# A change to a kernel

A Trainium2 kernel in raw Bass. Each change is traced through the code before it is run; then its result is given, and at the end why.

## The inputs

From the reference program:

~~~python
kernel_name = 'mk_conv_preact_d2_conv_nchw256_0340c3'
~~~

The reference program's inputs, by name, type and shape:

~~~text
x: float32 [8, 256, 128, 128]
L0_conv_w1: float32 [64, 256]
L0_conv_b1: float32 [64]
L0_conv_wd: float32 [64, 1, 3, 3]
L0_conv_bd: float32 [64]
L0_conv_w2: float32 [144, 64]
L0_conv_b2: float32 [144]
L1_conv_Wq: float32 [256, 256]
L1_conv_bq: float32 [256]
L1_conv_Wk: float32 [256, 256]
L1_conv_bk: float32 [256]
L1_conv_Wv: float32 [256, 256]
L1_conv_bv: float32 [256]
~~~

## The kernel

This version passes the check below. Parts that the changes do not touch are left out, as marked.

~~~python
from contextlib import ExitStack
import concourse.bass as bass
from concourse import mybir
F32 = mybir.dt.float32
BF16 = mybir.dt.bfloat16
FP16 = mybir.dt.float16
I32 = mybir.dt.int32
ALU = mybir.AluOpType
ACT = mybir.ActivationFunctionType
P = 128
IMAGES, CH, ROWS, COLS = 8, 256, 128, 128
HALVES = CH // P
PIX = ROWS * COLS
TAPS = 9
KW = 3
GROUPS = 16
GC = CH // GROUPS
CR = 64
ROW_W = (KW + 1) * KW * GROUPS
NW = ROW_W - GROUPS
LOAD_W = (6 * GROUPS, 8 * GROUPS, 6 * GROUPS)
LOAD_AT = (0, 6 * GROUPS, 14 * GROUPS)
BR = 4
NB = ROWS // BR
TAIL = 3
LOADS = ((NB - TAIL + 1) // 2, (NB - TAIL) // 2)
BP = BR * COLS
PADW = COLS + 2
RING = 8
ROWT = CH
ARENA = RING * ROWT + BR * TAPS * CH
FILLS = BR * HALVES // 4
PAIRS = ROWS // 2
HEADS = 8
GN_EPS = 1e-5
KSUM_EPS = 1e-6
EXPONENT = 0x7F800000
TINY = 1e-30
W_RANGE = 512.0
BIAS_ROWS = 96
EDGES = 3
NUM_COLS = P + 4
def two_block_kernel(nc, x, w1t, b1, wd, bd, w2t, b2, wk, bk, wq_in, wv_in, bq, bv, inside_in, turns_in, gmean_in, headmask_in, out,
# ... lines 44 to 46 left out
    with ExitStack() as ctx:
        def sb(name, shape, dt=F32):
            return ctx.enter_context(nc.sbuf_tensor(name, shape, dt))
        def sem(name):
            return ctx.enter_context(nc.semaphore(name))
        X = sb("X", [P, HALVES, PIX])
        w1_s = sb("w1_s", [P, HALVES, P])
# ... lines 54 to 62 left out
        ident = turns[:, 1, :]
# ... lines 64 to 83 left out
        xn = sb("xn", [P, 2, HALVES, BR, COLS])
        y = sb("y", [P, 2, KW, PADW])
        y_last = sb("y_last", [CR, COLS])
# ... lines 87 to 101 left out
        def piece(n):
            at[0] += n
            return arena[:, at[0] - n:at[0]]
# ... lines 105 to 107 left out
        XO = CH + 1
# ... lines 109 to 136 left out
        ps = ctx.enter_context(nc.psum_tensor("ps", [P, 8, 512], F32))
        XT_BANK, W_BANK, INV_BANK = 0, 4, 6
        Y_BANK, Y2_BANK = 2, 3
        KZ_BANK, KT_BANK, KX_BANK = 0, 2, 4
        QZ_BANK, NUM_BANK, OUT_BANK = 0, 2, 6
        GN_BANK = 0
        FOLD_BANK = 6
# ... lines 144 to 154 left out
        xn_ready = sem("xn_ready")
# ... lines 156 to 158 left out
        y_mm = sem("y_mm")
        y_halo = sem("y_halo")
        y_evac = sem("y_evac")
        y2_mm = sem("y2_mm")
        y2_evac = sem("y2_evac")
        xt_mm = sem("xt_mm")
# ... lines 165 to 199 left out
        N_CONST = 15
        block = ctx.enter_context(nc.Block())
        def images(eng, image):
            with eng.Fori(0, IMAGES - 1) as i:
                image(i, False)
            image(IMAGES - 1, True)
        def both_blocks(eng, involution, attention):
            involution(0)
            with eng.Fori(0, IMAGES - 1) as i:
                attention(i, False)
                involution(i + 1)
            attention(IMAGES - 1, True)
        def block_steps(eng, step):
            for s in range(-2, 2):
                step(s, s % 2)
            with eng.Fori(1, NB // 2 - 2) as j:
                step(2 * j, 0)
                step(2 * j + 1, 1)
            for s in range(NB - 4, NB):
                step(s, s % 2)
        def ahead(s, n):
            return not isinstance(s, int) or 0 <= s + n < NB
        def first(s, n):
            return isinstance(s, int) and s < n
        @block.sync
        def _(sp):
# ... lines 226 to 231 left out
            def load(i, t, par):
                sp.dma_start(X[:, :, bass.ds(t * BP, BP)], x_v[i, :, :, bass.ds(t * BP, BP)]).then_inc(x_loaded[par], 16)
# ... lines 234 to 245 left out
            sp.dma_start(wq_store, wq_parts).then_inc(wq_stored, 16)
            def image(i, last):
                def store_parts(u, t, half, par):
                    sp.wait_ge(xs_ready, PAIRS * i + u + 1)
                    sp.dma_start(x_store[:, bass.ds(t, 1), :, :, half * 2 * COLS:(half + 1) * 2 * COLS].rearrange("p t n h m -> p (t n) h m"),
                                 x_parts[:, par, :, :, :]).then_inc(parts_stored[par], 16)
                def load_parts(t, par):
                    for n in range(2):
                        sp.dma_start(q_parts[par][n], x_store[:, bass.ds(t, 1), n, :, :].rearrange("p t h m -> p (t h) m")).then_inc(q_loaded[par], 16)
                def load_later(t, par):
                    sp.wait_ge(qz_mm, 2 * (NB * i + t - 1))
                    load_parts(t, par)
                def store(t, par):
                    sp.wait_ge(out_ready, NB * i + t + 1)
                    sp.dma_start(out_v[i, :, :, bass.ds(t * BP, BP)], X[:, :, bass.ds(t * BP, BP)]).then_inc(out_stored[par], 16)
                def next_load(t_half, par):
                    if not last:
                        sp.wait_ge(out_stored[par], 16 * (NB // 2 * i + t_half + 1))
                        sp.wait_ge(x_loaded[par], 16 * (LOADS[par] * (i + 1) + t_half))
                        load(i + 1, 2 * t_half + par, par)
# ... lines 266 to 297 left out
                def place_tail(t):
                    if not last:
                        sp.wait_ge(out_stored[t % 2], 16 * (NB // 2 * i + t // 2 + 1))
                        sp.dma_start(X[:, :, t * BP:(t + 1) * BP], tail[:, t - (NB - TAIL), :, :]).then_inc(x_placed, 16)
                store(NB - 2, 0)
                if not last:
                    sp.wait_ge(tail_loaded, 16 * TAIL * (i + 1))
                place_tail(NB - 3)
# ... lines 306 to 312 left out
        def _(pool):
            def involution(i):
                def add_products(s, par, r):
                    row = BR * s + r
                    pool.wait_ge(mult_two, ROWS * i + row + 1)
                    if not (first(s, 1) and r < 2):
                        pool.wait_ge(inv_ready, ROWS * i + row - 1)
                    ins = nc.gpsimd.tensor_tensor(sums[:, r % 2, :, :], prod[:, r, 0:KW, :], prod[:, r, 2 * KW:TAPS, :], ALU.add)
                    ins.then_inc(sum_two, 1)
                    pool.wait_ge(mult_done, ROWS * i + row + 1)
                    pool.wait_ge(sum_two, ROWS * i + row + 1)
                    nc.gpsimd.tensor_tensor(sums[:, r % 2, 0, :], sums[:, r % 2, 0, :], prod[:, r, KW, :],
                                            ALU.add).then_inc(sum_done, 1)
                def add_block(s, par):
                    for r in range(BR):
                        add_products(s, par, r)
                add_block(0, 0)
                add_block(1, 1)
                with pool.Fori(1, NB // 2 - 1) as j:
                    add_block(2 * j, 0)
                    add_block(2 * j + 1, 1)
                add_block(NB - 2, 0)
                add_block(NB - 1, 1)
            def attention(i, last):
                def q_sum(t, par):
                    for h in range(HALVES):
                        pool.wait_ge(qz_read, 2 * (NB * i + t) + h + 1)
                        pool.wait_ge(ql_ready, 2 * (NB * i + t) + h + 1)
                        nc.gpsimd.tensor_tensor(q_sb[:, par, h, :], q_sb[:, par, h, :], q_act[:, par, h, :],
                                                ALU.add).then_inc(q_ready, 1)
                q_sum(0, 0)
                q_sum(1, 1)
                with pool.Fori(1, NB // 2) as j:
                    q_sum(2 * j, 0)
                    q_sum(2 * j + 1, 1)
            pool.wait_ge(wq_stored, 16)
            both_blocks(pool, involution, attention)
        @block.scalar
        def _(act):
            def gn_guess(n):
                act.wait_ge(gn_in, 3 * n + 3)
                nc.scalar.activation(gn_ln[:, :], gn_var[:, :], ACT.Ln)
                act.drain()
                nc.scalar.activation(gn_r0[:, :], gn_ln[:, :], ACT.Exp, scale=-0.5).then_inc(gn_root, 1)
            def normalise(i, b, par):
                if not first(b, 2):
                    act.wait_ge(xt_mm, FILLS * (NB * i + b - 1))
                for h in range(HALVES):
                    ins = nc.scalar.activation(
                        xn[:, par, h, :, :].rearrange("p r c -> p (r c)"), X[:, h, bass.ds(b * BP, BP)],
                        ACT.Identity, bias=gn_shift[:, h:h + 1], scale=gn_rstd[:, h:h + 1])
                ins.then_inc(xn_ready, 1)
            def y_out(i, b, par):
                act.wait_ge(y_mm, NB * i + b + 1)
                yp = ps[:, Y_BANK, 0:2 * COLS].rearrange("p (r c) -> p r c", r=2)
                def put(lo, dst, src):
                    return nc.scalar.activation(dst, src, ACT.Identity, bias=b1_s[lo:lo + CR, :])
                if first(b, 1):
                    nc.scalar.activation(y[0:CR, par, 0, 1:1 + COLS], ident[0:CR, :], ACT.Identity, scale=0.0)
                else:
                    put(CR, y[CR:P, 1 - par, 2:3, 1:1 + COLS], yp[CR:P, 0:1, :]).then_inc(y_halo, 1)
                    nc.scalar.copy(y[0:CR, par, 0, 1:1 + COLS], y_last[:, :])
                put(CR, y[CR:P, par, 0:2, 1:1 + COLS], yp[CR:P, :, :])
                put(0, y[0:CR, par, 1:3, 1:1 + COLS], yp[0:CR, :, :])
                if not (isinstance(b, int) and b == 0):
                    act.drain()
                put(0, y_last[:, :], yp[0:CR, 1, :]).then_inc(y_evac, 1)
                if isinstance(b, int) and b == NB - 1:
                    nc.scalar.activation(y[CR:P, par, 2, 1:1 + COLS], ident[CR:P, :], ACT.Identity, scale=0.0).then_inc(y_halo, 1)
            def y2_out(i, b, par):
                act.wait_ge(y2_mm, NB * i + b + 1)
                nc.scalar.activation(y2[:, par, :, 1:1 + COLS], ps[:, Y2_BANK, 0:2 * COLS].rearrange("p (r c) -> p r c", r=2),
                                     ACT.Identity, bias=bd_s[:, :]).then_inc(y2_evac, 1)
            def xt_out(i, b, par, f):
                if not first(b, 2):
                    act.wait_ge(mult_done, ROWS * i + BR * b - 5 + 2 * f)
                if first(b, 1) and f == 0:
                    act.wait_ge(ring_clear, i + 1)
                act.wait_ge(xt_mm, FILLS * (NB * i + b) + f + 1)
                r = par * BR + 2 * f
                nc.scalar.copy(ring[:, r:r + 2, :].rearrange("p r c -> p (r c)"), ps[:, XT_BANK + f, :]).then_inc(xt_evac, 1)
            def add_mean(i, s, pair):
                q = 2 * s + pair
                act.wait_ge(inv_ready, ROWS * i + 2 * q + 2)
                for h in range(HALVES):
                    ins = nc.scalar.activation(X[:, h, bass.ds(q * 2 * COLS, 2 * COLS)], ps[:, INV_BANK + pair, h * 2 * COLS:(h + 1) * 2 * COLS],
                                               ACT.Identity, bias=gn_mean[:, h:h + 1], accum_out=x1_lines[:, h, bass.ds(q, 1)])
                ins.then_inc(x1_done, 1)
            def sum_x1(i, b):
                act.wait_ge(x1_done, PAIRS * i + 2 * b + 2)
                for h in range(HALVES):
                    ins = nc.scalar.activation(unread[:, :], X[:, h, bass.ds(b * BP, BP)], ACT.Square, bias=gn_neg[:, h:h + 1],
                                               accum_out=x1_squares[:, h, bass.ds(b, 1)])
                    if h == 0:
                        act.drain()
                ins.then_inc(x1_summed, 1)
            def softplus_log(dst, z, scale=1.0):
                nc.scalar.activation(dst, z, ACT.Abs, scale=scale)
                act.drain()
                nc.scalar.activation(dst, dst, ACT.Exp, scale=-1.0)
                act.drain()
                return nc.scalar.activation(dst, dst, ACT.Ln, bias=1.0)
            nc.scalar.preload_act_table_set("natural_log_exp_and_others")
            act.wait_ge(init_done, 1)
            gn_guess(0)
            def involution(i):
                act.wait_ge(gn_ready, 2 * i + 1)
                normalise(i, 0, 0)
                normalise(i, 1, 1)
                def step(s, par):
                    if isinstance(s, int) and s == 1:
                        act.wait_ge(x_placed, 16 * TAIL * (i + 1))
                    starts = isinstance(s, int) and s < 0
                    if not starts and not first(s, 1):
                        add_mean(i, s - 1, 1)
                    if ahead(s, 2):
                        y_out(i, s + 2, par)
                    if isinstance(s, int) and s == -2:
                        xt_out(i, 0, 0, 0)
                        xt_out(i, 0, 0, 1)
                    if ahead(s, 1) and not starts:
                        xt_out(i, s + 1, 1 - par, 0)
                    if ahead(s, 1):
                        y2_out(i, s + 1, 1 - par)
                    if not starts:
                        add_mean(i, s, 0)
                    if ahead(s, 1) and not starts:
                        xt_out(i, s + 1, 1 - par, 1)
                    if ahead(s, 3) and not (isinstance(s, int) and s == -2):
                        normalise(i, s + 3, 1 - par)
                    if not starts and not first(s, 1):
                        act.drain()
                        sum_x1(i, s - 1)
                block_steps(act, step)
                act.drain()
            def attention(i, last):
                sum_x1(i, NB - 1)
                gn_guess(2 * i + 1)
                def k_pair(u, par):
                    act.wait_ge(kz_biased, PAIRS * i + u + 1)
                    if not first(u, 2):
                        act.wait_ge(k_ready, PAIRS * i + u - 1)
                    softplus_log(k_act[:, par, :], k_sb[:, par, :, :].rearrange("p t m -> p (t m)")).then_inc(kl_ready, 1)
                    act.wait_ge(kt_mm, PAIRS * i + u + 1)
                    if not first(u, 2):
                        act.wait_ge(kx_done, PAIRS * i + u - 1)
                    nc.scalar.copy(xt_sb[:, par, :, 0:CH], ps[:, KT_BANK + par, :].rearrange("p (t m) -> p t m", t=2)
                                   ).then_inc(kt_evac, 1)
# ... lines 461 to 465 left out
                def q_log(t, par):
                    if not first(t, 2):
                        act.wait_ge(q_ready, 2 * (NB * i + t) - 2)
                    for h in range(HALVES):
                        act.wait_ge(qz_mm, 2 * (NB * i + t) + h + 1)
                        z = ps[:, QZ_BANK + h, :]
                        nc.scalar.activation(q_act[:, par, h, :], z, ACT.Abs, scale=w_scale[:, 3:4], bias=bq_s[:, h:h + 1])
                        if first(t, 1) and h == 0:
                            act.wait_ge(kx_done, PAIRS * (i + 1))
                        if not first(t, 2) and h == 0:
                            act.wait_ge(num_mm, NB * i + t - 1)
                        nc.scalar.activation(q_sb[:, par, h, :], z, ACT.Relu, scale=w_scale[:, 3:4],
# ... lines 478 to 484 left out
                q_log(0, 0)
                if not last:
                    act.wait_ge(fold_in, 3 * i + 3)
                    for par in range(2):
# ... lines 489 to 491 left out
                        act.dma_start(tail[:, k, :, :], x_v[i + 1, :, :, t * BP:(t + 1) * BP]).then_inc(tail_loaded, 16)
                q_log(1, 1)
                with act.Fori(1, NB // 2) as j:
                    q_log(2 * j, 0)
                    q_log(2 * j + 1, 1)
                if not last:
                    gn_guess(2 * i + 2)
            both_blocks(act, involution, attention)
        @block.vector
        def _(dve):
            def stat(t):
                for h in range(HALVES):
                    nc.vector.bn_stats(stats[:, h, bass.ds(t, 1), :], X[:, h, bass.ds(t * BP, BP)])
            def stat_loaded(n, t, t_half, par):
                dve.wait_ge(x_loaded[par], 16 * (LOADS[par] * n + t_half + 1))
                stat(t)
            def groupnorm_start():
                dve.drain()
                for h in range(HALVES):
                    ins = nc.vector.bn_aggr(mean_var[:, h, :], stats[:, h, :, :].rearrange("p t s -> p (t s)"))
                ins.then_inc(gn_in, 1)
            def groupnorm_end(n, first_wait=None, second_wait=None):
                if first_wait is not None:
                    first_wait()
                dve.wait_ge(gn_mm, 2 * n + 1)
                means = ps[:, GN_BANK, 0:4].rearrange("p (h s) -> p h s", h=2)
                nc.vector.tensor_copy(gn_mean[:, :], means[:, :, 0])
                nc.vector.tensor_copy(gn_avg[:, :], means[:, :, 1])
                dve.drain()
                nc.vector.tensor_tensor(gn_dev[:, :], mean_var[:, :, 0], gn_mean[:, :], ALU.subtract)
                dve.drain()
                nc.vector.tensor_tensor(gn_dev[:, :], gn_dev[:, :], gn_dev[:, :], ALU.mult).then_inc(gn_in, 1)
                if second_wait is not None:
                    second_wait()
                dve.wait_ge(gn_mm, 2 * n + 2)
                nc.vector.scalar_tensor_tensor(gn_var[:, :], ps[:, GN_BANK, 4:6], GN_EPS, gn_avg[:, :],
                                               ALU.add, ALU.add).then_inc(gn_in, 1)
                groupnorm_root(n)
                nc.vector.reciprocal(gn_std[:, :], gn_rstd[:, :]).then_inc(std_in, 1)
            def groupnorm_x1(n):
                nc.vector.tensor_reduce(x1_tot[:, 0, :], x1_lines, mybir.AxisListType.X, ALU.add)
                nc.vector.tensor_reduce(x1_tot[:, 1, :], x1_squares, mybir.AxisListType.X, ALU.add).then_inc(gn_in, 2)
                dve.wait_ge(gn_mm, 2 * n + 2)
                far, square = ps[:, GN_BANK, 0:2], ps[:, GN_BANK, 2:4]
                nc.vector.scalar_tensor_tensor(gn_dev[:, :], far, 1.0 / PIX, gn_mean[:, :], ALU.mult, ALU.subtract)
                nc.vector.tensor_scalar(gn_avg[:, :], square, 1.0 / PIX, GN_EPS, ALU.mult, ALU.add)
                dve.drain()
                nc.vector.tensor_tensor(gn_mean[:, :], gn_mean[:, :], gn_dev[:, :], ALU.add)
                nc.vector.tensor_tensor(gn_dev[:, :], gn_dev[:, :], gn_dev[:, :], ALU.mult)
                dve.drain()
                nc.vector.tensor_tensor(gn_var[:, :], gn_avg[:, :], gn_dev[:, :], ALU.subtract).then_inc(gn_in, 1)
                groupnorm_root(n)
            def groupnorm_root(n):
                nc.vector.tensor_scalar(gn_neg[:, :], gn_mean[:, :], -1.0, None, ALU.mult)
                dve.wait_ge(gn_root, n + 1)
                nc.vector.tensor_tensor(gn_t[:, :], gn_r0[:, :], gn_r0[:, :], ALU.mult)
                dve.drain()
                nc.vector.scalar_tensor_tensor(gn_t[:, :], gn_t[:, :], -0.5, gn_var[:, :], ALU.mult, ALU.mult)
                dve.drain()
                nc.vector.scalar_tensor_tensor(gn_rstd[:, :], gn_t[:, :], 1.5, gn_r0[:, :], ALU.add, ALU.mult)
                dve.drain()
                nc.vector.tensor_tensor(gn_shift[:, :], gn_neg[:, :], gn_rstd[:, :], ALU.mult).then_inc(gn_ready, 1)
            def centre(row):
                return row[:, 4 * GROUPS:4 * GROUPS + GROUPS * (TAPS - 2)].rearrange("p (a g) -> p a g", g=GROUPS)[:, 0:TAPS - 2:TAPS - 3, :]
            def centre_parts(i):
                rest = place[0:1, 0:2 * GROUPS].rearrange("p (a g) -> p a g", a=2)
                mid = place[0:1, 2 * GROUPS:3 * GROUPS].bitcast(BF16).rearrange("p (a g) -> p a g", a=2)
                dve.wait_ge(std_mm, i + 1)
                nc.vector.tensor_tensor(rest, ps[0:1, W_BANK + 1, 0:2 * GROUPS].rearrange("p (g a) -> p a g", a=2), b2_mid[:, :, :], ALU.add)
                dve.drain()
                nc.vector.tensor_copy(centre(b2_parts[0:1, :]), rest)
                dve.drain()
                nc.vector.tensor_tensor(rest, rest, centre(b2_parts[0:1, :]), ALU.subtract)
                dve.drain()
                nc.vector.tensor_copy(mid, rest)
                dve.drain()
# ... lines 568 to 590 left out
            dve.drain()
            for half in range(2):
                lane = slice(half * CR, (half + 1) * CR)
                for e in range(2):
                    for o in range(2):
                        kh = 2 * e + half - o
                        if not 0 <= kh < KW:
                            continue
                        for kw in range(KW):
                            nc.vector.tensor_scalar(wdiag[lane, e, kw, o * CR:(o + 1) * CR], ident[lane, lane],
                                                    wd_s[lane, kh * KW + kw:kh * KW + kw + 1], None, ALU.mult)
            nc.vector.tensor_copy(b2_mid[:, :, :], centre(b2_row[0:1, :]))
            in_parts(b2_parts, b2_row[:, :], NW, EDGES).then_inc(init_done, 1)
            nc.vector.tensor_reduce(w_max[:, 0:1], wk_raw.rearrange("p h m -> p (h m)"), mybir.AxisListType.X, ALU.max,
                                    apply_absolute_value=True)
            nc.vector.tensor_reduce(w_max[:, 1:2], wq_raw.rearrange("p h m -> p (h m)"), mybir.AxisListType.X, ALU.max,
                                    apply_absolute_value=True).then_inc(w_max_in, 1)
            dve.wait_ge(w_max_mm, 1)
            nc.vector.tensor_reduce(w_pow[:, 0:2], ps[0:1, GN_BANK, 0:2 * P].rearrange("p (s n) -> p s n", s=2), mybir.AxisListType.X, ALU.max)
            dve.drain()
            nc.vector.tensor_scalar(w_pow[:, 0:2], w_pow[:, 0:2], TINY, None, ALU.max)
            dve.drain()
            nc.vector.tensor_scalar(w_pow[:, 0:2].bitcast(I32), w_pow[:, 0:2].bitcast(I32), EXPONENT, None, ALU.bitwise_and)
            dve.drain()
            nc.vector.tensor_scalar(w_pow[:, 2:4], w_pow[:, 0:2], 1.0 / W_RANGE, None, ALU.mult)
# ... lines 616 to 636 left out
            groupnorm_end(0)
            def involution(i):
                def products(s, par, r):
                    row = BR * s + r
                    dve.wait_ge(w_ready, PAIRS * i + 2 * s + r // 2 + 1)
                    if not first(s, 1):
                        dve.wait_ge(sum_done, ROWS * i + row - 3)
                        dve.wait_ge(last_used, ROWS * i + row - 3)
                    weight = ps[:, W_BANK + r // 2, 0:2 * ROW_W].rearrange("p (r h k g) -> p r h k g", r=2, h=KW + 1, k=KW)
                    taps = prod[:, r, :, :].rearrange("p (h k) n -> p h k n", h=KW)
                    def multiply(rows, kws, places):
                        n, m = len(range(KW)[rows]), len(range(KW)[kws])
                        return nc.vector.tensor_tensor(
                            taps[:, rows, kws, :].rearrange("p h k (g c) -> p h k g c", c=GC),
                            weight[:, r % 2, rows, kws, :].unsqueeze(4).to_broadcast([P, n, m, GROUPS, GC]),
                            places.unsqueeze(2).to_broadcast([P, n, m, CH]).rearrange("p h k (g c) -> p h k g c", c=GC), ALU.mult)
                    if first(s, 1) and r == 0:
                        dve.wait_ge(xt_evac, FILLS * NB * i + 1)
                    if r % 2 == 1 and not (isinstance(s, int) and s == NB - 1 and r == BR - 1):
                        dve.wait_ge(xt_evac, FILLS * (NB * i + s) + r // 2 + 2)
                    here = BR * par + r
                    above, below = (here - 1) % RING, (here + 1) % RING
                    if above < below:
                        multiply(slice(0, KW, 2), slice(0, KW), ring[:, above:below + 1:2, :]).then_inc(mult_two, 1)
                    else:
                        multiply(slice(0, 1), slice(0, KW), ring[:, above:above + 1, :])
                        multiply(slice(2, KW), slice(0, KW), ring[:, below:below + 1, :]).then_inc(mult_two, 1)
                    if r % 2 == 0:
                        if not first(s, 1):
                            dve.wait_ge(last_used, ROWS * i + row - 2)
                        for o in range(2):
                            nc.vector.tensor_tensor(
                                prod[:, r + o, KW + 1, :].rearrange("p (g a c) -> p g a c", g=GROUPS, a=2),
                                weight[:, o, 1:KW + 1:2, 1, :].rearrange("p a g -> p g a").unsqueeze(3).to_broadcast([P, GROUPS, 2, GC // 2]),
                                ring[:, here + o, :].rearrange("p (g a c) -> p g a c", g=GROUPS, a=2), ALU.mult)
                    multiply(slice(1, 2), slice(0, KW, 2), ring[:, here:here + 1, :]).then_inc(mult_done, 1)
                def step(s, par):
                    if not ahead(s, 0):
                        return
                    products(s, par, 0)
                    products(s, par, 1)
                    products(s, par, 2)
                    if isinstance(s, int) and s == NB - 1:
                        nc.vector.memset(xt[:, 0:ROWT], 0.0)
                        dve.drain()
                    products(s, par, 3)
                nc.vector.memset(ring[:, RING - 1, :], 0.0).then_inc(ring_clear, 1)
                dve.drain()
                centre_parts(i)
                dve.wait_ge(x_placed, 16 * TAIL * (i + 1))
                block_steps(dve, step)
            def attention(i, last):
# ... lines 689 to 698 left out
                nc.vector.memset(xt_sb[:, :, :, CH:XO], 1.0)
                def split_x(u, par, half=None):
                    if not first(u, 2):
                        dve.wait_ge(kt_mm, PAIRS * i + u - 1)
                        dve.wait_ge(parts_stored[par], 16 * (NB * i + half))
                    for h in range(HALVES):
                        nc.vector.tensor_scalar(xs[:, par, h, :], X[:, h, bass.ds(u * 2 * COLS, 2 * COLS)],
                                                gn_rstd[:, h:h + 1], gn_shift[:, h:h + 1], ALU.mult, ALU.add)
                    dve.drain()
                    nc.vector.tensor_copy(x_parts[:, par, 0, :, :], xs[:, par, :, :])
                    dve.drain()
                    nc.vector.tensor_tensor(x_parts[:, par, 1, :, :], xs[:, par, :, :], x_parts[:, par, 0, :, :],
                                            ALU.subtract).then_inc(xs_ready, 1)
                def k_bias(u, par):
                    dve.wait_ge(kz_mm, PAIRS * i + u + 1)
                    if not first(u, 2):
                        dve.wait_ge(kx_done, PAIRS * i + u - 1)
                    nc.vector.scalar_tensor_tensor(k_sb[:, par, :, :], ps[:, KZ_BANK + par, :].rearrange("p (t m) -> p t m", t=2), w_scale[:, 2:3],
                                                   bk_all[:, :].unsqueeze(1).to_broadcast([P, 2, CH]), ALU.mult, ALU.add).then_inc(kz_biased, 1)
                def k_sum(u, par):
                    dve.wait_ge(kl_ready, PAIRS * i + u + 1)
                    k = k_sb[:, par, :, :].rearrange("p t m -> p (t m)")
                    nc.vector.scalar_tensor_tensor(k, k, 0.0, k_act[:, par, :], ALU.max, ALU.add).then_inc(k_ready, 1)
# ... lines 722 to 739 left out
                dve.drain()
                nc.vector.tensor_scalar(ksum_eps[:, :], kx_sb[:, :, CH], KSUM_EPS, None, ALU.add)
                dve.drain()
                for h in range(HALVES):
                    nc.vector.tensor_scalar(kv_w[:, h, P:NUM_COLS], headmask[:, 0:P:32], ksum_eps[:, h:h + 1], None, ALU.mult)
                dve.wait_ge(fold_mm, 2 * i + 1)
                nc.vector.tensor_copy(ksum_row[:, :], ps[0:1, FOLD_BANK, 0:CH])
# ... lines 747 to 751 left out
                def numerators_of(t):
                    return ps[:, NUM_BANK:NUM_BANK + BR, 0:HALVES * NUM_COLS].rearrange("p c (h n) -> p c h n", h=HALVES)
                def reciprocals(t):
                    dve.wait_ge(num_mm, NB * i + t + 1)
                    nc.vector.reciprocal(rden[:, :, :, :], numerators_of(t)[:, :, :, P:NUM_COLS])
                def quotient(t, par, h):
                    return nc.vector.tensor_tensor(
                        ratio[:, par, :, h, :].rearrange("p c (g e) -> p c g e", g=4),
                        numerators_of(t)[:, :, h, 0:P].rearrange("p c (g e) -> p c g e", g=4),
                        rden[:, :, h, :].unsqueeze(3).to_broadcast([P, BR, 4, P // 4]), ALU.mult)
                def divide(t, par):
                    reciprocals(t)
                    dve.drain()
                    if not first(t, 2):
                        dve.wait_ge(out_mm, NB * i + t - 1)
                    quotient(t, par, 0)
                    quotient(t, par, 1).then_inc(ratio_ready, 1)
                def add_output(t):
                    xa = X[:, :, bass.ds(t * BP, BP)]
                    dve.wait_ge(out_mm, NB * i + t + 1)
                    nc.vector.tensor_tensor(xa, ps[:, OUT_BANK:OUT_BANK + 2, :], xa, ALU.add).then_inc(out_ready, 1)
                LAG = 4
                for t in range(LAG):
# ... lines 775 to 777 left out
                    if t > 0:
                        if not last:
                            dve.wait_ge(tail_loaded, 16 * TAIL * (i + 1))
                            for h in range(HALVES):
                                nc.vector.bn_stats(stats[:, h, NB - t, :], tail[:, TAIL - t, h, :])
                with dve.Fori(LAG // 2, NB // 2 - 1) as j:
                    for t, par in ((2 * j, 0), (2 * j + 1, 1)):
                        add_output(t - 1)
                        divide(t, par)
                        if not last:
                            stat_loaded(i + 1, t - LAG, j - LAG // 2, par)
                add_output(NB - 3)
                divide(NB - 2, 0)
                if not last:
                    for b in (NB - 6, NB - 5, NB - 4):
                        stat_loaded(i + 1, b, b // 2, b % 2)
                    groupnorm_start()
                    def first_wait():
                        reciprocals(NB - 1)
                        dve.drain()
                    def second_wait():
                        dve.wait_ge(out_mm, NB * (i + 1) - 2)
                        quotient(NB - 1, 1, 0)
                        quotient(NB - 1, 1, 1).then_inc(ratio_ready, 1)
                    groupnorm_end(2 * i + 2, first_wait, second_wait)
                    add_output(NB - 2)
                else:
                    add_output(NB - 2)
                    divide(NB - 1, 1)
                add_output(NB - 1)
            both_blocks(dve, involution, attention)
        @block.tensor
        def _(pe):
            mm = nc.tensor.matmul
            def groupnorm(n):
                pe.wait_ge(gn_in, 3 * n + 1)
                mm(ps[:, GN_BANK, 0:4], gmean[:, :], mean_var[:, :, :].rearrange("p h s -> p (h s)"),
                   start=True, stop=True).then_inc(gn_mm, 1)
                pe.wait_ge(gn_in, 3 * n + 2)
                mm(ps[:, GN_BANK, 4:6], gmean[:, :], gn_dev[:, :], start=True, stop=True).then_inc(gn_mm, 1)
            def groupnorm_x1(n):
                pe.wait_ge(gn_in, 3 * n + 2)
                mm(ps[:, GN_BANK, 0:4], gmean[:, :], x1_tot[:, :, :].rearrange("p s h -> p (s h)"),
                   start=True, stop=True).then_inc(gn_mm, 2)
            def keep_busy(bank, times):
                for _ in range(times):
                    mm(ps[:, bank, 0:KW * P], ident, turns[:, :, :].rearrange("p k n -> p (k n)"), start=True, stop=True)
            pe.wait_ge(init_done, 1)
            pe.wait_ge(w_max_in, 1)
            for n in range(2):
                ins = mm(ps[0:1, GN_BANK, n * P:(n + 1) * P], w_max[:, n:n + 1], ident, start=True, stop=True)
            ins.then_inc(w_max_mm, 1)
            pe.wait_ge(w_max_in, 2)
            mm(ps[:, GN_BANK, 0:4], one_row, w_pow[:, :], start=True, stop=True).then_inc(w_max_mm, 1)
            groupnorm(0)
            def involution(i):
                pe.wait_ge(std_in, i + 1)
                for h in range(HALVES):
                    ins = mm(ps[0:1, W_BANK + 1, h * GROUPS:(h + 1) * GROUPS], gn_std[:, h:h + 1], ident[:, 0:P:GC // 2], start=True, stop=True)
                ins.then_inc(std_mm, 1)
                def y_of(b, par):
                    pe.wait_ge(xn_ready, NB * i + b + 1)
                    if not first(b, 1):
                        pe.wait_ge(y_evac, NB * i + b)
                    for h in range(HALVES):
                        for half in range(2):
                            lane = slice(half * CR, (half + 1) * CR)
                            ins = mm(ps[lane, Y_BANK, 0:2 * COLS].rearrange("p (r c) -> p r c", r=2), w1_s[:, h, lane],
                                     xn[:, par, h, 1 - half::2, :], start=(h == 0), stop=(h == HALVES - 1))
                    ins.then_inc(y_mm, 1)
                def fill(b, par, f):
                    if not first(b, 1):
                        pe.wait_ge(xt_evac, FILLS * (NB * i + b - 1) + f + 1)
                    for c in range(2 * HALVES):
                        ins = mm(ps[:, XT_BANK + f, c * P:(c + 1) * P], xn[:, par, c % HALVES, 2 * f + c // HALVES, :], ident,
                                 start=True, stop=True, is_transpose=True)
                    ins.then_inc(xt_mm, 1)
                def depthwise(b, par):
                    pe.wait_ge(y_halo, NB * i + b + 1)
                    pe.wait_ge(y_evac, NB * i + b + 1)
                    if not first(b, 1):
                        pe.wait_ge(y2_evac, NB * i + b)
                    for e in range(2):
                        for kw in range(KW):
                            ins = mm(ps[:, Y2_BANK, 0:2 * COLS].rearrange("p (r c) -> p r c", r=2), wdiag[:, e, kw, :],
                                     y[:, par, e:e + 2, kw:kw + COLS], start=(e == 0 and kw == 0),
                                     stop=(e == 1 and kw == KW - 1))
                    ins.then_inc(y2_mm, 1)
                def weights(s, par, pair):
                    row = BR * s + 2 * pair
                    if pair == 0:
                        pe.wait_ge(y2_evac, NB * i + s + 1)
                    if not first(s, 1):
                        pe.wait_ge(mult_done, ROWS * i + row - 2)
                    if first(s, 1) and pair == 0:
                        pe.wait_ge(std_ready, i + 1)
                    both = ps[:, W_BANK + pair, 0:2 * ROW_W]
                    taps = both.rearrange("p (r h w g) -> p r h w g", r=2, h=KW + 1, w=KW)
                    mm(both.rearrange("p (r n) -> p r n", r=2)[:, :, 0:NW], inside_bf[:, :],
                       b2_parts[:, :].unsqueeze(1).to_broadcast([BIAS_ROWS, 2, NW]), start=True, stop=False)
                    for kw in range(KW):
                        n = LOAD_W[kw] // (2 * GROUPS)
                        ins = mm(taps[:, :, 0:n, kw, :], y2[:, par, pair, KW - 1 - kw:KW - 1 - kw + COLS],
                                 w2_s[:, LOAD_AT[kw]:LOAD_AT[kw] + LOAD_W[kw]].rearrange("p (r h g) -> p r h g", r=2, h=n),
                                 start=False, stop=(kw == KW - 1))
                    ins.then_inc(w_ready, 1)
                def turned(r, h, k, source, start=False, stop=False):
                    o = h * 256 + (r % 2) * P
                    return mm(ps[:, INV_BANK + r // 2, o:o + P], source, turns[:, k % KW, :],
                              start=start, stop=stop, is_transpose=True)
                def gather_last(s, par, r):
                    if not first(s, 1) and r % 2 == 0:
                        pe.wait_ge(x1_done, PAIRS * i + 2 * s + r // 2 - 1)
                    pe.wait_ge(mult_done, ROWS * i + BR * s + r + 1)
                    for h in range(HALVES):
                        for k in (KW + 1, KW + 2):
                            ins = turned(r, h, k, prod[:, r, k, h * P:(h + 1) * P],
                                         start=(r % 2 == 0 and h == 0 and k == KW + 1))
                    ins.then_inc(last_used, 1)
                def gather(s, par, r):
                    pe.wait_ge(sum_done, ROWS * i + BR * s + r + 1)
                    for h in range(HALVES):
                        for k in range(KW):
                            ins = turned(r, h, k, sums[:, r % 2, k, h * P:(h + 1) * P], stop=(r % 2 == 1 and h == 1 and k == KW - 1))
                    ins.then_inc(inv_ready, 1)
                def step(s, par):
                    now, before, nxt, nxt2 = ahead(s, 0), ahead(s, -1), ahead(s, 1), ahead(s, 2)
                    if not now:
                        y_of(s + 2, par)
                        if s == -2:
                            for f in range(FILLS):
                                fill(0, 0, f)
                        else:
                            depthwise(0, 0)
                        return
                    weights(s, par, 0)
                    if before:
                        gather_last(s - 1, 1 - par, 2)
                        gather(s - 1, 1 - par, 2)
                    weights(s, par, 1)
                    if before:
                        gather_last(s - 1, 1 - par, 3)
                        gather(s - 1, 1 - par, 3)
                    if nxt2:
                        y_of(s + 2, par)
                    if nxt:
                        fill(s + 1, 1 - par, 0)
                    gather_last(s, par, 0)
                    gather(s, par, 0)
                    if nxt:
                        depthwise(s + 1, 1 - par)
                    gather_last(s, par, 1)
                    gather(s, par, 1)
                    if nxt:
                        fill(s + 1, 1 - par, 1)
                block_steps(pe, step)
                for r in (2, 3):
                    gather_last(NB - 1, 1, r)
                    gather(NB - 1, 1, r)
            def attention(i, last):
                groupnorm_x1(2 * i + 1)
                keep_busy(INV_BANK + 1, 3)
                def k_of(u, par):
                    pe.wait_ge(xs_ready, PAIRS * i + u + 1)
                    if not first(u, 2):
                        pe.wait_ge(kz_biased, PAIRS * i + u - 1)
                    for t in range(2):
                        z = ps[:, KZ_BANK + par, t * CH:(t + 1) * CH]
                        for h in range(HALVES):
                            for xp, wp in ((0, 0), (0, 1), (1, 0)):
                                ins = mm(z, x_parts[:, par, xp, h, t * P:(t + 1) * P], wk_parts[:, wp, h, :],
                                         start=(h == 0 and xp == 0 and wp == 0), stop=(h == 1 and xp == 1))
                    ins.then_inc(kz_mm, 1)
                    if not first(u, 2):
                        pe.wait_ge(kt_evac, PAIRS * i + u - 1)
                    for t in range(2):
                        for h in range(HALVES):
                            o = t * CH + h * P
                            ins = mm(ps[:, KT_BANK + par, o:o + P], xs[:, par, h, t * P:(t + 1) * P], ident,
                                     start=True, stop=True, is_transpose=True)
                    ins.then_inc(kt_mm, 1)
                def kx_add(u, par):
                    pe.wait_ge(k_ready, PAIRS * i + u + 1)
                    pe.wait_ge(kt_evac, PAIRS * i + u + 1)
                    for t in range(2):
                        for h in range(HALVES):
                            ins = mm(ps[:, KX_BANK + h, 0:XO], k_sb[:, par, t, h * P:(h + 1) * P], xt_sb[:, par, t, :],
                                     start=(first(u, 1) and t == 0), stop=(isinstance(u, int) and u == PAIRS - 1 and t == 1))
                    ins.then_inc(kx_done, 1)
                k_of(0, 0)
                k_of(1, 1)
                kx_add(0, 0)
                with pe.Fori(1, PAIRS // 2) as j:
# ... lines 971 to 973 left out
                    kx_add(2 * j, 0)
                def q_of(t, par, h, half):
                    if h == 0:
                        pe.wait_ge(q_loaded[par], 32 * (NB // 2 * i + half + 1))
                    if not first(t, 1):
                        pe.wait_ge(qz_read, 2 * (NB * i + t) + h - 1)
                    z = ps[:, QZ_BANK + h, :]
                    for xp, wp in ((0, 0), (0, 1), (1, 0)):
                        for ih in range(HALVES):
                            ins = mm(z, wq_parts[:, wp, ih, h * P:(h + 1) * P], q_parts[par][xp][:, ih, :],
                                     start=(xp == 0 and wp == 0 and ih == 0), stop=(xp == 1 and ih == 1))
                    ins.then_inc(qz_mm, 1)
                pe.wait_ge(w_loaded, 32 * (i + 1))
# ... lines 987 to 990 left out
                for h in range(HALVES):
                    mm(ps[0:1, FOLD_BANK, h * P:(h + 1) * P], kx_sb[:, h, CH:XO], ident, start=True, stop=True)
                for ih in range(HALVES):
                    for h in range(HALVES):
                        o = ih * CH + h * P
                        ins = mm(ps[:, FOLD_BANK + 1, o:o + P], kx_sb[:, h, ih * P:(ih + 1) * P], ident,
                                 start=True, stop=True, is_transpose=True)
                ins.then_inc(fold_mm, 1)
                pe.wait_ge(fold_in, 3 * i + 2)
                for h in range(HALVES):
                    kv = ps[:, FOLD_BANK, h * P:(h + 1) * P]
                    for ih in range(HALVES):
                        mm(kv, kxt_sb[:, ih, h * P:(h + 1) * P], wv[:, ih, h * P:(h + 1) * P],
                           start=(ih == 0), stop=False)
                    ins = mm(kv, ksum_row[:, h * P:(h + 1) * P], bv_row[:, h * P:(h + 1) * P],
                             start=False, stop=True)
                ins.then_inc(fold_mm, 1)
                def numerators(t, par):
                    pe.wait_ge(q_ready, 2 * (NB * i + t) + 2)
                    if first(t, 1):
                        pe.wait_ge(fold_in, 3 * i + 3)
                    else:
                        pe.wait_ge(ratio_ready, NB * i + t)
                    for c in range(BR):
                        for h in range(HALVES):
                            ins = mm(ps[:, NUM_BANK + c, h * NUM_COLS:(h + 1) * NUM_COLS],
                                     q_sb[:, par, h, c * P:(c + 1) * P], kv_w[:, h, :], start=True, stop=True)
                    ins.then_inc(num_mm, 1)
                def turn(t, par):
                    pe.wait_ge(ratio_ready, NB * i + t + 1)
                    if not first(t, 1):
                        pe.wait_ge(out_ready, NB * i + t)
                    for h in range(HALVES):
                        for c in range(BR):
                            ins = mm(ps[:, OUT_BANK + h, c * P:(c + 1) * P], ratio[:, par, c, h, :], ident,
                                     start=True, stop=True, is_transpose=True)
                    ins.then_inc(out_mm, 1)
                def c_step(t, par, half):
                    if half is not None:
                        q_of(t + 1, 1 - par, 0, half)
                        q_of(t + 1, 1 - par, 1, half)
                    if not first(t, 1):
                        turn(t - 1, 1 - par)
                    numerators(t, par)
                c_step(0, 0, 0)
                c_step(1, 1, 1)
                with pe.Fori(1, NB // 2 - 1) as j:
                    c_step(2 * j, 0, j)
                    c_step(2 * j + 1, 1, j + 1)
                c_step(NB - 2, 0, NB // 2 - 1)
                c_step(NB - 1, 1, None)
                if not last:
                    groupnorm(2 * i + 2)
                turn(NB - 1, 1)
                if not last:
                    keep_busy(NUM_BANK, 1)
            both_blocks(pe, involution, attention)
_OUT = "out_dram"
def kernel(**inputs):
    import numpy as np
    import concourse.bacc as bacc
    from concourse.bass_utils import run_bass_kernel_spmd
    a = {k: np.asarray(v) for k, v in inputs.items()}
    w1t = a["L0_conv_w1"].T
    w2 = a["L0_conv_w2"].reshape(GROUPS, KW, KW, CR).transpose(3, 2, 1, 0)
    w2_pair = [np.zeros((2, CR, 2, n // (2 * GROUPS), GROUPS), np.float32) for n in LOAD_W]
    for kw in range(KW):
        for r in range(2):
            w2_pair[kw][r, :, r, 0:KW] = w2[:, kw]
            if kw == 1:
                w2_pair[kw][r, :, r, KW] = w2[:, 1, 1]
    w2_pair = np.concatenate([w.reshape(P, -1) for w in w2_pair], axis=1)
    b2_taps = a["L0_conv_b2"].reshape(GROUPS, KW, KW).transpose(1, 2, 0)
    b2_edges = np.zeros((EDGES, KW + 1, KW, GROUPS), np.float32)
    b2_edges[0, 0:KW] = b2_taps
    b2_edges[0, KW, 1] = b2_taps[1, 1]
    b2_edges[1, 0:KW, 0] = b2_taps[:, 0]
    b2_edges[2, 0:KW, KW - 1] = b2_taps[:, KW - 1]
    inside = np.zeros((EDGES, 32, P), np.float32)
    inside[:, 0] = 1
    inside[:, 1, P - 1] = -1
    inside[:, 2, 0] = -1
    arrays = {
        "x": a["x"],
        "w1t": np.concatenate([w1t, w1t], axis=1),
        "b1": np.concatenate([a["L0_conv_b1"]] * 2).reshape(P, 1),
        "wd": np.concatenate([a["L0_conv_wd"].reshape(CR, TAPS)] * 2),
        "bd": np.concatenate([a["L0_conv_bd"]] * 2).reshape(P, 1),
        "w2t": w2_pair,
        "b2": b2_edges.reshape(EDGES, ROW_W)[:, 0:NW],
        "wk": a["L1_conv_Wk"].T,
        "bk": np.broadcast_to(a["L1_conv_bk"], (P, CH)),
        "wq": a["L1_conv_Wq"].T,
        "wv": a["L1_conv_Wv"].T,
        "bq": a["L1_conv_bq"].reshape(HALVES, P).T,
        "bv": a["L1_conv_bv"].reshape(1, CH),
    }
    c = np.arange(P)
    arrays.update({
        "inside": inside.reshape(BIAS_ROWS, P).astype(mybir.dt.np(BF16)),
        "turns": np.stack([np.roll(np.eye(P, dtype=np.float32), 1 - kw, axis=1) for kw in range(KW)], axis=1),
        "gmean": ((c[:, None] // 8 == c[None, :] // 8) / 8.0).astype(np.float32),
        "headmask": (c[:, None] // 32 == c[None, :] // 32).astype(np.float32),
    })
    arrays = {f"{k}_in": np.ascontiguousarray(v) for k, v in arrays.items()}
    nc = bacc.Bacc("TRN2", target_bir_lowering=False, num_devices=1)
    args = [nc.dram_tensor(k, v.shape, mybir.dt.from_np(v.dtype), kind="ExternalInput").ap() for k, v in arrays.items()]
    args.append(nc.dram_tensor(_OUT, (IMAGES, CH, ROWS, COLS), F32, kind="ExternalOutput").ap())
    args.append(nc.dram_tensor("x_store", (P, NB, 2, HALVES, BP), FP16, kind="Internal").ap())
    args.append(nc.dram_tensor("wq_store", (P, 2, HALVES, CH), FP16, kind="Internal").ap())
    two_block_kernel(nc, *args)
    r = run_bass_kernel_spmd(nc, [arrays], core_ids=[0])
    return r.results[0][_OUT]
~~~

## The check

Each version is built for the chip and then run in the instruction-level simulator with its race detector on. The run must end, and the outputs must be finite and agree with the reference within bounds. A version can fail by a data race, a semaphore race, a deadlock, NaN or inf, wrong values, a read of memory that it has not written, or a refusal by the build. The simulator fills memory that was never written with NaN and refuses most reads of bytes that still belong to an earlier tile. The race detector takes semaphore waits and drains, with what follows from them, as order. Queue order serves between TensorE's matmuls and transposes, except in the row-tile case below; on another engine it does not order a compute instruction's write after an earlier compute instruction's read, whatever the distance. It also counts as data races, when nothing orders them, two engines on one PSUM bank and 32-partition quadrant, reads included; two matmuls from different row tiles of one tiling mode into one bank and quadrant; and two Pool instructions in which different Q7 cores both read or both write the same 16 partitions, the cores being counted from each operand's start partition. A wait on an engine's compute instruction covers its earlier compute instructions. Most reads of SBUF or PSUM bytes last written under another tensor's name are refused, padding included.

## Change 1, to the kernel above

~~~diff
--- before.py
+++ after.py
@@ -364,7 +364,8 @@
                 ins.then_inc(xn_ready, 1)
             def y_out(i, b, par):
                 act.wait_ge(y_mm, NB * i + b + 1)
-                yp = ps[:, Y_BANK, 0:2 * COLS].rearrange("p (r c) -> p r c", r=2)
+                bank = W_BANK if isinstance(b, int) and b == 1 else Y_BANK
+                yp = ps[:, bank, 0:2 * COLS].rearrange("p (r c) -> p r c", r=2)
                 def put(lo, dst, src):
                     return nc.scalar.activation(dst, src, ACT.Identity, bias=b1_s[lo:lo + CR, :])
                 if first(b, 1):
@@ -510,7 +511,7 @@
                 for h in range(HALVES):
                     ins = nc.vector.bn_aggr(mean_var[:, h, :], stats[:, h, :, :].rearrange("p t s -> p (t s)"))
                 ins.then_inc(gn_in, 1)
-            def groupnorm_end(n, first_wait=None, second_wait=None):
+            def groupnorm_end(n, first_wait=None, second_wait=None, third_wait=None):
                 if first_wait is not None:
                     first_wait()
                 dve.wait_ge(gn_mm, 2 * n + 1)
@@ -526,7 +527,7 @@
                 dve.wait_ge(gn_mm, 2 * n + 2)
                 nc.vector.scalar_tensor_tensor(gn_var[:, :], ps[:, GN_BANK, 4:6], GN_EPS, gn_avg[:, :],
                                                ALU.add, ALU.add).then_inc(gn_in, 1)
-                groupnorm_root(n)
+                groupnorm_root(n, third_wait)
                 nc.vector.reciprocal(gn_std[:, :], gn_rstd[:, :]).then_inc(std_in, 1)
             def groupnorm_x1(n):
                 nc.vector.tensor_reduce(x1_tot[:, 0, :], x1_lines, mybir.AxisListType.X, ALU.add)
@@ -541,8 +542,10 @@
                 dve.drain()
                 nc.vector.tensor_tensor(gn_var[:, :], gn_avg[:, :], gn_dev[:, :], ALU.subtract).then_inc(gn_in, 1)
                 groupnorm_root(n)
-            def groupnorm_root(n):
+            def groupnorm_root(n, third_wait=None):
                 nc.vector.tensor_scalar(gn_neg[:, :], gn_mean[:, :], -1.0, None, ALU.mult)
+                if third_wait is not None:
+                    third_wait()
                 dve.wait_ge(gn_root, n + 1)
                 nc.vector.tensor_tensor(gn_t[:, :], gn_r0[:, :], gn_r0[:, :], ALU.mult)
                 dve.drain()
@@ -798,8 +801,9 @@
                     def second_wait():
                         dve.wait_ge(out_mm, NB * (i + 1) - 2)
                         quotient(NB - 1, 1, 0)
+                    def third_wait():
                         quotient(NB - 1, 1, 1).then_inc(ratio_ready, 1)
-                    groupnorm_end(2 * i + 2, first_wait, second_wait)
+                    groupnorm_end(2 * i + 2, first_wait, second_wait, third_wait)
                     add_output(NB - 2)
                 else:
                     add_output(NB - 2)
@@ -830,11 +834,30 @@
             pe.wait_ge(w_max_in, 2)
             mm(ps[:, GN_BANK, 0:4], one_row, w_pow[:, :], start=True, stop=True).then_inc(w_max_mm, 1)
             groupnorm(0)
-            def involution(i):
+            def first_rows(b, par, y_bank):
+                for h in range(HALVES):
+                    for half in range(2):
+                        lane = slice(half * CR, (half + 1) * CR)
+                        ins = mm(ps[lane, y_bank, 0:2 * COLS].rearrange("p (r c) -> p r c", r=2), w1_s[:, h, lane],
+                                 xn[:, par, h, 1 - half::2, :], start=(h == 0), stop=(h == HALVES - 1))
+                ins.then_inc(y_mm, 1)
+            def begin(i):
                 pe.wait_ge(std_in, i + 1)
                 for h in range(HALVES):
                     ins = mm(ps[0:1, W_BANK + 1, h * GROUPS:(h + 1) * GROUPS], gn_std[:, h:h + 1], ident[:, 0:P:GC // 2], start=True, stop=True)
                 ins.then_inc(std_mm, 1)
+                pe.wait_ge(xn_ready, NB * i + 1)
+                first_rows(0, 0, Y_BANK)
+                for f in range(FILLS):
+                    for c in range(2 * HALVES):
+                        ins = mm(ps[:, XT_BANK + f, c * P:(c + 1) * P], xn[:, 0, c % HALVES, 2 * f + c // HALVES, :], ident,
+                                 start=True, stop=True, is_transpose=True)
+                    ins.then_inc(xt_mm, 1)
+                pe.wait_ge(xn_ready, NB * i + 2)
+                first_rows(1, 1, W_BANK)
+            def involution(i):
+                if isinstance(i, int) and i == 0:
+                    begin(0)
                 def y_of(b, par):
                     pe.wait_ge(xn_ready, NB * i + b + 1)
                     if not first(b, 1):
@@ -903,11 +926,7 @@
                 def step(s, par):
                     now, before, nxt, nxt2 = ahead(s, 0), ahead(s, -1), ahead(s, 1), ahead(s, 2)
                     if not now:
-                        y_of(s + 2, par)
-                        if s == -2:
-                            for f in range(FILLS):
-                                fill(0, 0, f)
-                        else:
+                        if s == -1:
                             depthwise(0, 0)
                         return
                     weights(s, par, 0)
@@ -1041,9 +1060,9 @@
                 c_step(NB - 1, 1, None)
                 if not last:
                     groupnorm(2 * i + 2)
+                    keep_busy(QZ_BANK + 1, 3)
+                    begin(i + 1)
                 turn(NB - 1, 1)
-                if not last:
-                    keep_busy(NUM_BANK, 1)
             both_blocks(pe, involution, attention)
 _OUT = "out_dram"
 def kernel(**inputs):
~~~

### Trace

1. The hunks, in order.
   - `y_out`: for integer b == 1 the source is bank 4 (`W_BANK`), else bank 2.
   - `groupnorm_end` / `groupnorm_root`: a `third_wait` callback, run after `gn_neg` and before the `gn_root` wait.
   - DVE attention: `quotient(NB - 1, 1, 1)` with `ratio_ready` moves from `second_wait` to `third_wait`. It reads NUM banks 2..5 and writes `ratio`.
   - PE: new `first_rows` (y_mm) and `begin`: std matmuls to bank 5, block 0 rows to bank 2, transposes to banks 0 and 1, block 1 rows to bank 4. `involution` calls it only for integer 0.
   - PE `step`: the `y_of` and `fill(0, 0, f)` calls for s < 0 go; `depthwise(0, 0)` stays at s = -1.
   - PE attention tail: `keep_busy(QZ_BANK + 1, 3)` on bank 1 and `begin(i + 1)` come before `turn(NB - 1, 1)`; `keep_busy(NUM_BANK, 1)` goes.

2. Calls of `begin`. `both_blocks` runs `involution(0)` with a Python int, so begin(0) runs once. The loop runs i = 0..6, where attention(i, False) calls begin(1)..begin(7), and `involution(i + 1)` has a loop expression, so no second call. attention(7, True) makes none. That is eight calls for eight images.

3. Counts. FILLS = 4*2//4 = 2 and NB = 32. Image i used to give y_mm one per block, 32 in all. Now begin gives 2 and `y_of` runs for s+2 = 2..31, which gives 30. xt_mm: begin gives 2 and fill(1..31) gives 62, total 64 = FILLS*NB. std_mm is one per image. All come from PE, in order, and every wait names a cumulative value: none of these semaphores has a second incrementing engine.

4. Does begin(i+1) deadlock before turn(31)?
   - It waits `std_in >= i+2`. DVE reaches that reciprocal after the `num_mm` wait (numerators(31), issued earlier in PE), `gn_mm` 2n+1 and 2n+2 (`groupnorm(2*i+2)`, issued earlier), `out_mm >= 32(i+1)-2` (turn(29), already issued), and `gn_root`.
   - `gn_root` comes from ACT `gn_guess(2*i+2)`, which needs gn_in 3n+3. That is incremented on `gn_var`, before `third_wait`.
   - Then begin waits xn_ready 32(i+1)+1 and +2. ACT leaves attention, waits gn_ready 2(i+1)+1 and runs `normalise` for blocks 0 and 1; `first(b, 2)` skips the xt_mm wait. None of this needs turn(31).
   - DVE's `add_output(NB - 2)` needs out_mm 32i+31, given by turn(30) inside `c_step(NB - 1, 1, None)`. It yields out_ready 32i+31, the count turn(31) waits for. turn(31) also needs ratio_ready 32i+32, incremented in `third_wait` before `std_in`.
   - No cycle appears.

5. Can ACT block on the ring before PE is free? `xt_out(i, 0, 0, 0)` waits `ring_clear >= i+1`, which DVE gives after `add_output(NB - 1)`, hence after turn(31). PE waits on no xt_evac or y_evac inside begin, so it gets to turn(31) anyway.

6. Moved quotient. It reads `rden`, drained in `first_wait`, and banks 2..5 filled under num_mm. `ratio[:, 1]` was last read by turn(29), covered by the out_mm wait in `second_wait`, earlier on the same queue. Could PE overwrite the banks meanwhile? PE runs groupnorm on bank 0 and keep_busy on bank 1, then stops at `std_in`. That increment is on a later DVE instruction, and a wait on an engine's compute instruction covers its earlier compute instructions. So banks 2, 4 and 5 are free when begin writes. Between `gn_neg` and its reader `gn_shift` the drains remain.

7. Keep_busy on bank 1: columns 0:384. The last use was z for h = 1 of t = 31, read by ACT `Abs` and `Relu`. numerators(31) waits q_ready 2(32i+31)+2, and Pool incremented that only after qz_read and ql_ready for h = 1. q_log is partly left out, but the printed `Abs` read precedes ql_ready's chain by name and the Relu precedes qz_read. DVE at this time reads bank 0 and the NUM banks, not bank 1. Operands `ident` and `turns` are constants; the result is unread. Later transposes into bank 1 use start=True on the same engine.

8. Banks 0 and 1 under begin's transposes. DVE's last bank 0 reads (`means`, the `gn_var` input) precede std_in. ACT's z reads precede `normalise` on its queue, so the xn_ready wait covers them. For image 0, printed readers of the earlier bank 0 matmuls are on DVE, before `groupnorm_end(0)`.

9. Bank 4 for block 1. The first writer is begin. ACT's y_out(i, 1, 1), at s = -1, waits y_mm 32i+2 and reads bank 4: both halo and main puts go through `yp`. b is the int -1+2 = 1, so the branch holds at build. The next writer is `weights(0, 0, 0)`, which waits `y2_evac >= 32i+1`. ACT's step(-1) issues y_out(1) and then y2_out(0), so that wait covers the bank 4 reads. Does y2_out(0) arrive? depthwise(0, 0) needs y_halo 32i+1, incremented in y_out(1), and y_evac 32i+1, from y_out(0). Both follow from begin alone.

10. Bank 2. begin writes block 0; y_out(0) reads it. The next writer is y_of(2) in step(0), with the wait y_evac 32i+2, after y_out(1) and so after y_out(0). The removed y_of(1) wait on y_evac guarded bank 2 only; block 1 no longer uses it. Middle trips keep `y_evac >= 32i+b` and bank 2; b = 31 likewise.

11. Bank 5. The std row sits in partition 0. `centre_parts` reads it after std_mm, on DVE after `add_output(NB - 1)`. Between them PE writes banks 2, 0, 1, 4 and then 6, 7. weights pair 1 follows pair 0's `std_ready` wait on the same queue. centre_parts is partly left out; its printed read is the one covered.

12. Cross-engine bank overlap in the new window. ACT reads bank 2 while PE writes banks 0, 1 and 4, then 6 and 7; ACT reads banks 0 or 1 only after xt_mm. DVE's `add_output(30)` reads banks 6 and 7 while PE is in begin, and turn(31) waits out_ready first. Per the Trainium skill's PSUM page, colliding is judged per bank and quadrant; none is shared here.

13. SBUF. y_out for the next image can now run before turn(31). It writes `y` and `y_last`, separate tensors whose previous PE readers finished in the prior involution; turn(31) reads `ratio` and `ident`. Ring writes still wait for ring_clear. `xn[:, 0]` is rewritten by normalise(2) after xt_mm 2(32i+1), which begin's second transpose group supplies after block 0's matmuls. `xn[:, 1]` is rewritten by normalise(3) after fill(1), later in PE order than first_rows(1).

14. Legality. Each first_rows output is 256 fp32 in one bank at partition 0 or 64, full K = 128, one row tile, with the same operands as `y_of`. The start/stop pairing is h = 0 then h = 1, on disjoint quadrants per lane.

15. Weighing: no fault was found. The riskiest new access is block 1's output in bank 4, used by NUM before and by the weights after. It is closed by `pe.wait_ge(std_in, i + 1)` in front and by `pe.wait_ge(y2_evac, NB * i + s + 1)` behind. The forecast is a pass.

Verdict before the run: it passes the check (chance of passing: 91 in 100).

### Result

The version failed with a data race.

~~~text
RaceCondition: Single-core race (core 0)
READ(y_last) without proper synchronization with prior op WRITE(y_last) which is Activation instruction #10, but this READ is only synchronized with Activation instructions through #6.
Prior Instruction I-1155 : ACT Activation out=[dt.float32@y_last_set:[[128, 64], [1, 128]]] in=[dt.float32@ps_set+1152:[[4096, 64], [1, 128]], dt.float32@b1_s_set:[[1, 64], [1, 1]], 1, 0] func=ActivationFunctionType.Identity  update:S[y_evac]++1
Current Instruction I-1163 : ACT TensorCopy out=[dt.float32@y_set+391:[[780, 64], [1, 128]]] in=[dt.float32@y_last_set:[[128, 64], [1, 128]]] 
~~~

## Trying a fix

The message reports a read of `y_last` by I-1163, the `nc.scalar.copy` in `y_out` for b = 1, against ACT #10, the `y_last` put of `y_out` for b = 0. Counting image 0: two activations in `gn_guess(0)`, four in `normalise`, then four in `y_out(0)`, the last being #10. The ordering through #6 is `xn_ready` 2, which PE awaits before block 1's `y_mm`. Before, `y_of(1)` also waited `y_evac >= NB * i + 1`, so `y_mm` 2 carried the write of `y_last` back to ACT. `first_rows(1, 1, W_BANK)` in `begin` has no such wait. The repair must order that write before the copy for b = 1. A drain on ACT does so without holding PE. Blocks from 2 on still go through `y_of`; other accesses of `y_last` already have drains.

~~~diff
--- before.py
+++ after.py
@@ -373,4 +373,6 @@
                 else:
                     put(CR, y[CR:P, 1 - par, 2:3, 1:1 + COLS], yp[CR:P, 0:1, :]).then_inc(y_halo, 1)
+                    if isinstance(b, int) and b == 1:
+                        act.drain()
                     nc.scalar.copy(y[0:CR, par, 0, 1:1 + COLS], y_last[:, :])
                 put(CR, y[CR:P, par, 0:2, 1:1 + COLS], yp[CR:P, :, :])
~~~

The drain completes `y_out(0)`, including #10, before the copy reads `y_last`. It waits only for earlier ACT work, so it adds no semaphore count and no cycle. The later drain still separates the copy from the next `y_last` write and orders the second `y_evac` increment after the first. Writes of `y` by blocks 0 and 1 are disjoint. The remaining risk is a second race in the early `begin` window, perhaps against a left-out line, that this one hid. Chance of passing: 87 in 100.

The patched version passed the check.

The pass confirms that the message's pair was the fault and that no second one stood behind it in the check; the patched version was not run on a chip. The drain cures it: it completes block 0's `y_last` write before the copy. Change 1 stays whole, and no printed line shows another place to mend.

## Why change 1 failed

The deciding rule is the check's: it takes semaphore waits and drains, with what follows from them, as order, and on ACT queue order does not stand in for them between this write and this read. Before the change, the order came through PE: `y_of` waited on `y_evac` before raising the `y_mm` that ACT awaits.

Chip harm is unclear. The Trainium skill's VectorE page measures stale same-engine reads, a ScalarE case included, but says one intervening DVE op removes them. Here two ring copies and the halo put intervene on ACT.

The trace in hindsight. Step 10 went wrong: "The removed y_of(1) wait on y_evac guarded bank 2 only". It was assumed that a wait written for a PSUM bank carries nothing else, although `y_evac` is incremented on the very instruction that writes `y_last`.

Step 13 named `y_last` but grouped it with `y` as having "previous PE readers". No printed PE line reads `y_last`; its reader is ACT's own `nc.scalar.copy`. Listing that writer and reader, then looking for a drain, would have shown the gap: before the patched version, the only `act.drain()` in `y_out` came after the copy and was skipped at b == 0.

Step 9 asked what the `y2_evac` wait proves about bank 4, but took `y_mm` 32i+2 only as the signal that starts `y_out(1)`, without asking which earlier ACT writes it still covers. Its "Both follow from begin alone" is also too strong: for images after the first, `y_out(1)` stands on ACT's queue behind `xt_out(i, 0, 0, 0)` and its `ring_clear` wait, which by step 5 needs turn(31). PE issues turn(31) before `depthwise(0, 0)`, so no deadlock follows. Step 7's order of the Relu before `qz_read` is not shown false, but it rests on lines of `q_log` that are left out. The bank and deadlock findings are not contradicted by the runs.

To carry over. When a change drops a cross-engine wait, for instance because a PSUM buffer has moved, list every read and write that the awaited increment covers. Check that each later access that conflicts with one of them, such as an ACT copy of a row that ACT itself wrote, is still ordered after it by a chain of waits or a drain.
